# A change to a kernel

A Trainium2 kernel in raw Bass. Each change is traced through the code before it is run; then its result is given, and at the end why.

## The inputs

The reference program's inputs, by name, type and shape:

~~~text
x: float32 [16, 128, 128]
ctx_1024: float32 [16, 128, 128]
L0_xattn_Wq: float32 [16, 128, 64]
L0_xattn_Wk: float32 [16, 128, 64]
L0_xattn_Wv: float32 [16, 128, 64]
L0_xattn_Wo: float32 [1024, 128]
L0_ffn_w_gate: float32 [352, 128]
L0_ffn_w_up: float32 [352, 128]
L0_ffn_w_down: float32 [128, 352]
L1_xattn_Wq: float32 [128, 1024]
L1_xattn_Wk: float32 [128, 1024]
L1_xattn_Wv: float32 [128, 1024]
L1_xattn_Wk_ip: float32 [128, 1024]
L1_xattn_Wv_ip: float32 [128, 1024]
L1_xattn_Wo: float32 [1024, 128]
L1_xattn_bo: float32 [128]
L1_ffn_rw1: float32 [128, 512]
L1_ffn_rb1: float32 [512]
L1_ffn_rw2: float32 [512, 8]
L1_ffn_rb2: float32 [8]
L1_ffn_w1: float32 [8, 128, 512]
L1_ffn_b1: float32 [8, 512]
L1_ffn_w2: float32 [8, 512, 128]
L1_ffn_b2: float32 [8, 128]
~~~

## The kernel

This version passes the check below. Parts that the changes do not touch are left out, as marked.

~~~python
from contextlib import ExitStack
import concourse.bass as bass
from concourse import mybir
ALU = mybir.AluOpType
ACT = mybir.ActivationFunctionType
AX_X = mybir.AxisListType.X
F32 = mybir.dt.float32
F32R = mybir.dt.float32r
I32 = mybir.dt.int32
U32 = mybir.dt.uint32
P = 128
B, S, D = 16, 128, 128
H, HD = 16, 64
INNER = H * HD
PAIR = 2
GROUPS = B // PAIR
HB = 4
BLOCKS = H // HB
STEPS = BLOCKS * 2
TILES = HB * HD // P
TEXT = 77
FF = 352
FT = [(0, 128), (128, 128), (256, FF - 256)]
QB = 16
E, HID, TOPK = 8, 512, 2
KT_HID = HID // P
QUAD = 4
# ... lines 28 to 31 left out
EXPONENT = 0x7F800000
# ... lines 33 to 37 left out
def build_program(nc, x, ctx_in, L0_Wq, L0_Wk, L0_Wv, L0_Wo, w_gate, w_up, w_down,
# ... lines 39 to 43 left out
    def sbuf(name, shape, dt=F32, mem=None):
# ... lines 45 to 47 left out
    with keep:
# ... lines 49 to 60 left out
        fz = sbuf("fz", [P, PAIR, D])
# ... lines 62 to 82 left out
        NQ = PAIR * FF
        q_xn = sbuf("q_xn", [P, NQ], F32, mem)
        q_c = sbuf("q_c", [P, NQ], F32, mem)
        q_scale = [sbuf(f"q_scale{i}", [P, 3, NQ // QB], F32, mem) for i in range(2)]
        fx = sbuf("fx", [P, PAIR, D], F32, mem)
        fy = sbuf("fy", [P, PAIR, D], F32, mem)
        fqT_hi = sbuf("fqT_hi", [P, PAIR, S], F32R, mem)
        fqT_lo = sbuf("fqT_lo", [P, PAIR, S], F32R, mem)
# ... lines 91 to 144 left out
        pf = psum_banks(["pf0", "pf1"], mem)
# ... lines 146 to 169 left out
        class Chain:
            def __init__(self, eng, name):
                self.eng, self.sem, self.n = eng, sem(name), 0
            def rebase(self, n):
                self.n = n
            def mark(self, ins):
                ins.then_inc(self.sem, 1)
                self.n = self.n + 1
            def need(self):
                self.eng.wait_ge(self.sem, self.n)
            def link(self, ins):
                ins.then_inc(self.sem, 1)
                self.n = self.n + 1
                self.eng.wait_ge(self.sem, self.n)
        def wait_pos(eng, s, n):
            if not isinstance(n, int) or n > 0:
                eng.wait_ge(s, n)
        def norm_sems(l):
            return {k: sem(f"norm{l}_{k}") for k in ("stats", "rstd", "xn", "xnT", "hi", "lo")}
        NS = {0: norm_sems(0)}
        norm_chain = [sem("norm0_chain")]
        def norm_stats(dve, l):
# ... lines 192 to 200 left out
            nc.vector.tensor_scalar(rstd[:, :], mean_var[:, :, 1], EPS, None, ALU.add).then_inc(NS[l]["stats"], 1)
        def norm_low(dve, l):
            with dve.Fori(0, QUADS // 2) as r:
                for j in range(2):
                    q = 2 * r + j
                    dve.wait_ge(NS[l]["hi"], q + 1)
                    nc.vector.tensor_tensor(xnT_lo[:, bass.ds(q * QUAD, QUAD), :],
                                            pn[j][:, :].rearrange("p (b s) -> p b s", b=QUAD),
                                            xnT_hi[:, bass.ds(q * QUAD, QUAD), :].bitcast(F32),
                                            ALU.subtract).then_inc(NS[l]["lo"], 1)
        def norm_gpsimd(pool, l):
# ... lines 212 to 214 left out
            nc.gpsimd.tensor_tensor(shift[:, :], mean_var[:, :, 0], rstd[:, :], ALU.mult).then_inc(NS[l]["rstd"], 1)
            pool.wait_ge(NS[l]["rstd"], 2)
            nc.gpsimd.tensor_scalar(shift[:, :], shift[:, :], -1.0, None, ALU.mult).then_inc(NS[l]["rstd"], 1)
        def norm_scalar(act, l):
            act.wait_ge(NS[l]["rstd"], 3)
            with act.Fori(0, QUADS // 2) as r:
                for j in range(2):
# ... lines 222 to 226 left out
                    ins.then_inc(NS[l]["xn"], 1)
                for j in range(2):
                    q = 2 * r + j
                    act.wait_ge(NS[l]["xnT"], q + 1)
                    nc.scalar.activation(xnT_hi[:, bass.ds(q * QUAD, QUAD), :],
                                         pn[j][:, :].rearrange("p (b s) -> p b s", b=QUAD),
                                         ACT.Copy).then_inc(NS[l]["hi"], 1)
        def norm_tensor(pe, l):
            def quad(q, j):
                pe.wait_ge(NS[l]["xn"], q + 1)
# ... lines 237 to 242 left out
            with pe.Fori(1, QUADS // 2) as r:
                for j in range(2):
                    quad(2 * r + j, j)
        SS = {k: sem(k) for k in
              ("scores_ready", "masked", "shifted", "exp_ready", "sums_ready", "probs_ready", "pT_ready",
               "pT_copied", "heads_ready", "heads_copied", "out_ready", "x_updated", "q_ready", "k_ready",
               "v_ready", "q_copied", "k_copied", "v_copied", "ctx_staged", "max_ready", "sum_ready",
               "w_quant", "wT_ready", "w_hi", "w_lo", "centerA", "msA", "rstdA", "xq", "tA", "hiA", "loA", "gate",
               "tanh", "gate_read", "up", "h", "hq", "hT", "hT_copied", "down", "x_ffn", "centerC", "msC", "rstdC", "xnC",
               "tC", "hiC", "loC", "centerD", "msD", "rstdD", "xnD", "tD", "hiD", "loD")}
        NG = 2 * GROUPS
# ... lines 254 to 258 left out
            return l0_hi[:, i, :], l0_lo[:, i, :]
        WQ = [l0w(0), l1w("Wq")]
        WK = [[l0w(1)], [l1w("Wk"), l1w("Wk_ip")]]
        WV = [[l0w(2)], [l1w("Wv"), l1w("Wv_ip")]]
# ... lines 263 to 287 stand in the diff
        def three_pass(pe, psum, w, w_cols, act_hi, act_lo, start=True, stop=True):
            hi, lo = w
            nc.tensor.matmul(psum, lo[:, w_cols], act_hi, start=start, stop=False)
            nc.tensor.matmul(psum, hi[:, w_cols], act_lo, start=False, stop=False)
            return nc.tensor.matmul(psum, hi[:, w_cols], act_hi, start=False, stop=stop)
        def trunk_tensor(pe):
# ... lines 294 to 310 left out
            def project_v(m, G, hb, lay, last):
                if hb == 0:
                    pe.wait_ge(SS["ctx_staged"], G + 1)
# ... lines 314 to 316 left out
                for bb in range(PAIR):
                    dst = bank[:, bb * 256:(bb + 1) * 256]
                    n = 0
                    for i, (w_hi, w_lo) in enumerate(WV[lay]):
                        for st, w in ((st_lo, w_hi), (st_hi, w_lo), (st_hi, w_hi)):
                            ins = nc.tensor.matmul(dst, st[i][:, bb, :], w[:, cols], start=(n == 0),
# ... lines 323 to 325 left out
            def weights_slot(s):
                if s in (3, 5):
                    i = s // 2 - 1
                    pe.wait_ge(SS["w_quant"], i + 1)
                    for t, (r0, rn) in enumerate(FT):
                        ins = nc.tensor.transpose(pf[i][:, r0:r0 + rn], fw_raw[0:rn, i, t, :], ident[0:rn, 0:rn])
                    ins.then_inc(SS["wT_ready"], 1)
                if s == 7:
                    pe.wait_ge(SS["w_quant"], 3)
                    pe.wait_ge(SS["w_lo"], 1)
# ... lines 336 to 356 stand in the diff
                if s == 3 and c is not None:
                    pe.wait_ge(SS["hT_copied"], PAIR * (c + 1))
                    for b in range(PAIR):
                        for t, (r0, rn) in enumerate(FT):
                            ins = nc.tensor.matmul(pf[1][:, b * D:(b + 1) * D], hqT[0:rn, b, t, :], dnT[0:rn, t, :],
                                                   start=(t == 0), stop=(t == len(FT) - 1))
                    ins.then_inc(SS["down"], 1)
                if s in (4, 6) and a is not None:
                    i = s // 2 - 2
                    if i == 0:
# ... lines 367 to 373 stand in the diff
                        dst = pf[b][:, 0:FF]
                        nc.tensor.matmul(dst, fqT_lo[:, b, :], guT_hi[:, i, :], start=True, stop=False)
                        nc.tensor.matmul(dst, fqT_hi[:, b, :], guT_lo[:, i, :], start=False, stop=False)
                        ins = nc.tensor.matmul(dst, fqT_hi[:, b, :], guT_hi[:, i, :], start=False, stop=True)
                    ins.then_inc(SS["gate"] if i == 0 else SS["up"], 1)
                if s == 5 and c is not None:
                    pe.wait_ge(SS["xnC"], c + 1)
                    if a is not None:
                        pe.wait_ge(SS["gate_read"], a + 1)
                    for b in range(PAIR):
                        ins = nc.tensor.transpose(pf[1][:, b * S:(b + 1) * S], fy[:, b, :], ident[:, :])
                    ins.then_inc(SS["tC"], 1)
                if s == 7 and d is not None:
                    pe.wait_ge(SS["xnD"], d + 1)
                    if a is not None:
                        pe.wait_ge(SS["h"], a + 1)
                    wait_pos(pe, SS["loD"], d)
                    for b in range(PAIR):
                        ins = nc.tensor.transpose(pf[0][:, b * S:(b + 1) * S], fz[:, b, :], ident[:, :])
                    ins.then_inc(SS["tD"], 1)
            def step(G, g, s, lay, prev, first=False, last=False, nxt=None, f=None):
                n = G * STEPS + s
                nxt = lay if nxt is None else nxt
                if s < STEPS:
                    hb, par = s // 2, s % 2
                    m = G * BLOCKS + hb
# ... lines 400 to 404 left out
                    rows = slice(HD * par, HD * par + HD)
                    for t in range(TILES):
                        for bb in range(PAIR):
                            j = t * PAIR + bb
# ... lines 409 to 415 stand in the diff
                        project_v(m, G, hb, lay, last and hb == BLOCKS - 1)
                    elif hb + 1 < BLOCKS:
                        project_q(m + 1, g, hb + 1, lay)
                        project_k(m + 1, g, hb + 1, lay)
                    elif not last:
                        if nxt != lay:
                            pe.wait_ge(s_split1, 2 * GROUPS)
                        if nxt == 1:
                            pe.wait_ge(SS["loC"], 1 if nxt != lay else g + 2)
                        project_q(m + 1, 0 if nxt != lay else g + 1, 0, nxt)
# ... lines 426 to 432 stand in the diff
                    wait_pos(pe, SS["pT_copied"], n - 2)
                    for j in range(HB):
                        ins = nc.tensor.transpose(ps_pT[:, j * S:(j + 1) * S], probs[s % 2][:, j, :], ident[:, :])
                    ins.then_inc(SS["pT_ready"], 1)
                if s % 2 == 0 and (s >= 4 or not first) and s < STEPS + 4:
                    mr = G * BLOCKS + (s - 4) // 2
# ... lines 439 to 451 left out
                if s % 2 == 1 and (s >= 5 or not first) and s < STEPS + 4:
                    mr = G * BLOCKS + (s - 5) // 2
# ... lines 454 to 457 left out
                    if with_bias:
                        nc.tensor.matmul(ps_heads[:, 0:PAIR * D], ones_row[:, :], bo2[:, :, :],
                                         start=True, stop=False, skip_group_check=True)
                    for bb in range(PAIR):
                        for t in range(TILES):
                            ins = nc.tensor.matmul(ps_heads[:, bb * D:(bb + 1) * D], headsT[:, bb, t, :],
# ... lines 464 to 469 left out
            trunk(pe, step)
        def trunk_scalar(act):
            def copy_qk(m, hb):
                act.wait_ge(SS["q_ready"], m + 1)
                nc.scalar.activation(QT[hb % 2][:, :, :, :].rearrange("p t b s -> p (t b s)"),
                                     ps_proj[(3 * hb + 1) % 2][:, :], ACT.Copy,
                                     scale=float(HD) ** -0.5).then_inc(SS["q_copied"], 1)
                act.wait_ge(SS["k_ready"], m + 1)
                nc.scalar.activation(KT[hb % 2][:, :, :, :],
                                     ps_proj[(3 * hb) % 2][:, :].rearrange("p (t s b) -> p t b s", t=TILES, b=PAIR),
                                     ACT.Copy).then_inc(SS["k_copied"], 1)
            def weights_slot(s):
                if s in (3, 5):
                    i = s // 2 - 1
                    act.wait_ge(SS["wT_ready"], i + 1)
                    nc.scalar.activation(guT_hi[:, i, :], pf[i][:, 0:FF], ACT.Copy).then_inc(SS["w_hi"], 1)
                if s == 7:
                    act.wait_ge(SS["wT_ready"], 3)
                    for t, (r0, rn) in enumerate(FT):
                        ins = nc.scalar.activation(dnT[0:rn, t, :], pf[0][0:rn, t * P:(t + 1) * P], ACT.Copy)
                    ins.then_inc(SS["w_hi"], 1)
            def mean_square(g, which, src, name):
                act.wait_ge(SS["center" + name], g + 1)
                wait_pos(act, SS["rstd" + name], 2 * g - 1)
                for b in range(PAIR):
                    ins = nc.scalar.activation(fsq[:, b, :], src[:, b, :], ACT.Square, scale=float(D) ** -0.5,
                                               accum_out=fms[:, which, b:b + 1])
                ins.then_inc(SS["ms" + name], 1)
            def high(g, bank, name):
                act.wait_ge(SS["t" + name], g + 1)
# ... lines 500 to 508 stand in the diff
                        if b == 0:
                            wait_pos(act, SS["down"], c)
                        nc.scalar.activation(hqT[:, b, 0:2, :].rearrange("p t s -> p (t s)"),
# ... lines 512 to 534 stand in the diff
                n = G * STEPS + s
                if s < STEPS:
                    hb, par = s // 2, s % 2
                    m = G * BLOCKS + hb
                    if par == 0 and (hb + 1 < BLOCKS or not last):
                        copy_qk(m + 1, (hb + 1) % BLOCKS)
                    if par == 1:
                        act.wait_ge(SS["v_ready"], m + 1)
# ... lines 543 to 555 stand in the diff
                    nc.scalar.activation(probsT[(s - 2) % 4][:, :, :].rearrange("p h s -> p (h s)"),
                                         ps_pT[:, :], ACT.Copy).then_inc(SS["pT_copied"], 1)
                if s % 2 == 0 and (s >= 4 or not first) and s < STEPS + 4:
                    mr = G * BLOCKS + (s - 4) // 2
                    act.wait_ge(SS["heads_ready"], mr + 1)
# ... lines 561 to 568 stand in the diff
        def trunk_vector(dve):
            chain, count = Chain(dve, "t_chain"), {}
            def update_x(mr, g):
# ... lines 572 to 574 left out
                nc.vector.tensor_tensor(xs, ps_heads[:, 0:PAIR * D].rearrange("p (b d) -> p b d", b=PAIR), xs,
                                        ALU.add).then_inc(SS["x_updated"], 1)
            def over_keys(v, width):
                return v.rearrange("p (h a) -> p h a", a=1).broadcast_to([P, HB, width])
            def bc_d(v):
                return v.rearrange("p (b a) -> p b a", a=1).broadcast_to([P, PAIR, D])
            def bc_q(v):
                return v.rearrange("p (n a) -> p n a", a=1).broadcast_to([P, v.shape[-1], QB])
            def blocks(t, n):
                return t[:, 0:n].rearrange("p (n q) -> p n q", q=QB)
            def q_max(qs, src, n):
                chain.mark(nc.vector.tensor_reduce(qs[:, 2, 0:n // QB], src, AX_X, ALU.max,
                                                   apply_absolute_value=True))
            def q_inverse(qs, n):
                sc, inv, amax = (qs[:, i, 0:n // QB] for i in range(3))
                chain.need()
                chain.mark(nc.vector.tensor_scalar(sc, amax, 1.0 / 6.0, 1e-12, ALU.mult, ALU.max))
                chain.need()
# ... lines 593 to 617 stand in the diff
                    if stage == 0 and i == 0:
                        dve.wait_ge(s_fw, 16 * 5)
                    if stage == 2 and i > 0:
                        dve.wait_ge(SS["w_quant"], i)
                    n = FF if i == 2 else len(FT) * P
                    src = dw_raw[:, :] if i == 2 else fw_raw[:, i, :, :].rearrange("p t n -> p (t n)")
                    v, qs = src.rearrange("p (n q) -> p n q", q=QB), q_scale[i % 2]
                    if stage == 0:
                        q_max(qs, v, n)
# ... lines 627 to 642 stand in the diff
                    nc.vector.tensor_tensor(guT_lo[:, i, :], pf[i][:, 0:FF], guT_hi[:, i, :].bitcast(F32),
                                            ALU.subtract).then_inc(SS["w_lo"], 1)
            def row_sums(which, xs):
                chain.mark(nc.vector.tensor_reduce(fmean[:, which, :], xs, AX_X, ALU.add))
            def center(which, dst, xs, name):
                chain.need()
                nc.vector.scalar_tensor_tensor(out=dst[:, :, :], in0=bc_d(fmean[:, which, :]), scalar=-1.0 / D,
                                               in1=xs, op0=ALU.mult, op1=ALU.add).then_inc(SS["center" + name], 1)
            def scale_rows(g, which, dst, name):
                dve.wait_ge(SS["rstd" + name], 2 * g + 2)
                return nc.vector.tensor_tensor(dst[:, :, :], dst[:, :, :], bc_d(frstd[:, which, :]), ALU.mult)
            def low(g, bank, name):
                dve.wait_ge(SS["hi" + name], g + 1)
                nc.vector.tensor_tensor(xnT_lo[:, bass.ds(g * PAIR, PAIR), :],
                                        bank[:, 0:PAIR * S].rearrange("p (b s) -> p b s", b=PAIR),
                                        xnT_hi[:, bass.ds(g * PAIR, PAIR), :].bitcast(F32),
                                        ALU.subtract).then_inc(SS["lo" + name], 1)
# ... lines 660 to 718 stand in the diff
                        dve.wait_ge(SS["x_updated"], (GROUPS + d + 1) * BLOCKS)
                    if at == (5, 1):
# ... lines 721 to 727 stand in the diff
                if a is not None:
                    if at == (4, 3):
                        dve.wait_ge(SS["tanh"], a + 1)
                        for b in range(PAIR):
# ... lines 732 to 754 stand in the diff
                    if first:
                        weights_slot(s, i)
                    slot(s % STEPS, i, **f)
                if s == 0:
                    if isinstance(G, int) and G == GROUPS + 1:
                        count["before"] = chain.n
# ... lines 761 to 768 stand in the diff
                    else:
                        update_x(G * BLOCKS + (s - 6) // 2, GROUPS - 1 if prev != lay else g - 1)
                if s < STEPS:
# ... lines 772 to 774 left out
                    src = ps_scores[s % 2][:, :].rearrange("p (h s) -> p h s", h=HB)
                    if lay == 0:
                        nc.vector.tensor_tensor(sc[:, :, :], src,
                                                causal[:, :].rearrange("p (a s) -> p a s", a=1).broadcast_to([P, HB, S]),
                                                ALU.add).then_inc(SS["masked"], 1)
                        dve.wait_ge(SS["masked"], n + 1)
                        src = sc[:, :, :]
                    for i, (k0, k1) in enumerate(SEGS[lay]):
                        ins = nc.vector.tensor_reduce(neg_max[:, s % 4, i, :], src[:, :, k0:k1], AX_X, ALU.max,
                                                      negate=True)
                    ins.then_inc(SS["max_ready"], 1)
                part(0)
                p4, before = (s - 1) % 4, prev if s == 0 else lay
                if (s >= 1 or not first) and s - 1 < STEPS:
                    dve.wait_ge(SS["exp_ready"], n)
                    for i, (k0, k1) in enumerate(SEGS[before]):
                        ins = nc.vector.tensor_reduce(sums[:, p4, i, :], scores[p4][:, :, k0:k1], AX_X, ALU.add)
                    ins.then_inc(SS["sum_ready"], 1)
                part(1)
                if s < STEPS:
                    dve.wait_ge(SS["max_ready"], n + 1)
                    for i, (k0, k1) in enumerate(SEGS[lay]):
                        ins = nc.vector.tensor_tensor(sc[:, :, k0:k1], src[:, :, k0:k1],
                                                      over_keys(neg_max[:, s % 4, i, :], k1 - k0), ALU.add)
                    ins.then_inc(SS["shifted"], 1)
                if (s >= 1 or not first) and s - 1 < STEPS:
# ... lines 801 to 803 left out
                part(2)
                part(3)
            trunk(dve, step)
        def trunk_gpsimd(pool):
            def stage(G, g, lay):
                for i, (k0, k1) in enumerate(SEGS[lay]):
                    for st, src in ((st_hi, ctxT_hi), (st_lo, ctxT_lo)):
                        ins = nc.gpsimd.tensor_copy(st[i][:, :, k0:k1],
                                                    src[:, bass.ds(g, 1), k0:k1, :].rearrange("p g s b -> p (g b) s"))
                ins.then_inc(SS["ctx_staged"], 1)
            def rstd_of(g, which, name):
                pool.wait_ge(SS["ms" + name], g + 1)
                nc.gpsimd.tensor_tensor(frstd[:, which, :], fms[:, which, :], eps_sb[:, :],
                                        ALU.add).then_inc(SS["rstd" + name], 1)
# ... lines 818 to 827 stand in the diff
            def step(G, g, s, lay, prev, first=False, last=False, nxt=None, f=None):
                n = G * STEPS + s
                nxt = lay if nxt is None else nxt
                slot(s % STEPS, **f)
                if (s >= 1 or not first) and s - 1 < STEPS:
                    r = (s - 1) % 4
                    pool.wait_ge(SS["sums_ready"], n)
                    wait_pos(pool, SS["pT_ready"], n - 2)
                    for i, (k0, k1) in enumerate(SEGS[prev if s == 0 else lay]):
                        ins = nc.gpsimd.tensor_tensor(probs[(s - 1) % 2][:, :, k0:k1], scores[r][:, :, k0:k1],
                                                      rsums[:, r, i, :].rearrange("p (h a) -> p h a", a=1)
                                                      .broadcast_to([P, HB, k1 - k0]), ALU.mult)
                    ins.then_inc(SS["probs_ready"], 1)
                if lay == 0:
                    hi, lo, loaded, n_loads, split, per = l1_hi, l1_lo, s_big1, 5, s_split1, L1_COLS // GROUPS
                else:
                    hi, lo, loaded, n_loads, split, per = moe_hi, moe_lo, s_bigm, 2, s_splitm, MOE_COLS // GROUPS
                s_copy, s_low = ((1, 3), (5, 6))[lay]
                if s == s_copy:
                    if isinstance(g, int) and g == 0:
                        pool.wait_ge(loaded, 16 * n_loads)
                        if lay == 1:
                            pool.wait_ge(SS["x_updated"], GROUPS * BLOCKS)
                    cols = bass.ds(g * per, per)
                    nc.gpsimd.tensor_copy(hi[:, cols], big_raw[:, cols]).then_inc(split, 1)
                if s == s_low:
                    cols = bass.ds(g * per, per)
                    pool.wait_ge(split, 2 * g + 1)
                    nc.gpsimd.tensor_tensor(lo[:, cols], big_raw[:, cols], hi[:, cols].bitcast(F32),
                                            ALU.subtract).then_inc(split, 1)
                if s == STEPS - 1 and not last:
                    pool.wait_ge(SS["v_ready"], (G + 1) * BLOCKS)
                    if nxt != lay:
                        for st in (st_hi, st_lo):
                            nc.gpsimd.memset(st[0][:, :, TEXT:S].bitcast(F32), 0.0)
                            nc.gpsimd.memset(st[1][:, :, 0:TEXT].bitcast(F32), 0.0)
                    stage(G + 1, 0 if nxt != lay else g + 1, nxt)
            stage(0, 0, 0)
            trunk(pool, step)
# ... lines 867 to 872 left out
        def moe_tensor(pe):
            pe.wait_ge(s_splitm, 2 * GROUPS)
# ... lines 875 to 890 left out
            with pe.Fori(1, QUADS) as q:
                router(q)
            pe.wait_ge(s_w2, 16)
            def experts(q):
# ... lines 895 to 900 left out
                def second(e, k):
# ... lines 902 to 904 left out
                    for b in range(QUAD):
                        ins = nc.tensor.matmul(pm_y[e % 2][:, b * D:(b + 1) * D], hidT[k][:, b, :],
# ... lines 907 to 926 left out
        def moe_scalar(act):
# ... lines 928 to 930 left out
            nc.scalar.activation(biasT[:, :], pm_b[:, 0:nb], ACT.Copy).then_inc(MS["bias_copied"], 1)
# ... lines 932 to 945 left out
            def experts(q):
                for e in range(E):
# ... lines 948 to 954 left out
                    if e == 0:
                        act.wait_ge(MS["gT"], q + 1)
                        wait_pos(act, MS["b2y"], q)
                        nc.scalar.activation(gatesT[:, :, :].rearrange("e b s -> e (b s)"), pm_b[0:E, :],
                                             ACT.Copy).then_inc(MS["gT_copied"], 1)
# ... lines 960 to 962 left out
        def moe_vector(dve):
            with dve.Fori(0, QUADS) as q:
                dve.wait_ge(MS["lg"], q + 1)
                lq = logits[:, bass.ds(q * QUAD, QUAD), :]
                nc.vector.tensor_tensor(lq, pm_l[:, 0:QUAD * E].rearrange("p (b e) -> p b e", b=QUAD),
                                        rb2_bc[:, :].rearrange("p (a e) -> p a e", a=1).broadcast_to([P, QUAD, E]),
                                        ALU.add).then_inc(MS["lg_copied"], 1)
# ... lines 970 to 974 left out
            nc.vector.tensor_tensor(gate_p[:, 0, :], top_val[:, :, 1], top_val[:, :, 0],
                                    ALU.subtract).then_inc(MS["dif"], 1)
# ... lines 977 to 982 left out
            chain = Chain(dve, "m_chain")
# ... lines 984 to 995 left out
            nc.vector.tensor_tensor(gates[:, :, :], pick[:, 0, :, :], pick[:, 1, :, :],
                                    ALU.add).then_inc(MS["gates"], 1)
            dve.wait_ge(MS["gates"], 1)
            def experts(q):
# ... lines 1000 to 1014 left out
                xq = x_sb[:, bass.ds(q * QUAD, QUAD), :]
                nc.vector.tensor_tensor(xq, pm_l[:, :].rearrange("p (b d) -> p b d", b=QUAD), xq,
                                        ALU.add).then_inc(MS["x_b2"], 1)
# ... lines 1018 to 1031 left out
        def setup_scalar(act):
            for i in range(3):
                act.wait_ge(s_w0[i], 16)
                nc.scalar.activation(l0_hi[:, i, :], w_raw[i][:, :], ACT.Copy).then_inc(s_split0_hi, 1)
            for q in range(QUADS):
                act.wait_ge(s_ctxp, q + 1)
                nc.scalar.activation(ctx_view(ctxT_hi, q), ctx_psum(q), ACT.Copy).then_inc(s_ctx_hi, 1)
        def setup_vector(dve):
            for i in range(3):
                dve.wait_ge(s_split0_hi, i + 1)
                nc.vector.tensor_tensor(l0_lo[:, i, :], w_raw[i][:, :], l0_hi[:, i, :].bitcast(F32),
                                        ALU.subtract).then_inc(s_split0_lo, 1)
            for q in range(QUADS):
                dve.wait_ge(s_ctx_hi, q + 1)
                nc.vector.tensor_tensor(ctx_view(ctxT_lo, q), ctx_psum(q), ctx_view(ctxT_hi, q).bitcast(F32),
                                        ALU.subtract).then_inc(s_ctx_lo, 1)
        block = keep.enter_context(nc.Block())
        @block.sync
        def _(sp):
# ... lines 1051 to 1071 left out
            sp.wait_ge(s_split1, 2 * GROUPS)
# ... lines 1073 to 1075 left out
            sp.wait_ge(SS["loC"], GROUPS)
# ... lines 1077 to 1112 left out
        def _(pe):
# ... lines 1114 to 1120 left out
            pe.wait_ge(SS["loD"], GROUPS)
# ... lines 1122 to 1153 left out
~~~

## The check

Each version is built for the chip and then run in the instruction-level simulator with its race detector on. The run must end, and the outputs must be finite and agree with the reference within bounds. A version can fail by a data race, a semaphore race, a deadlock, NaN or inf, wrong values, a read of memory that it has not written, or a refusal by the build. The simulator fills memory that was never written with NaN and refuses most reads of bytes that still belong to an earlier tile.

## Change 1, to the kernel above

~~~diff
--- before.py
+++ after.py
@@ -263,25 +263,25 @@
         def groups_of(G, g):
             if isinstance(G, int):
                 return {k: v if 0 <= v < GROUPS else None
-                        for k, v in (("a", G - GROUPS + 2), ("c", G - GROUPS + 1), ("d", G - GROUPS - 1))}
-            return {"a": g + 2, "c": g + 1, "d": g - 1}
+                        for k, v in (("n", G - GROUPS + 3), ("a", G - GROUPS + 2), ("c", G - GROUPS + 1), ("d", G - GROUPS - 1))}
+            return {"n": g + 3, "a": g + 2, "c": g + 1, "d": g - 1}
         def trunk(eng, step):
             for s in range(STEPS):
                 step(0, 0, s, 0, 0, first=True, f=groups_of(0, 0))
-            with eng.Fori(1, GROUPS - 2) as g:
+            with eng.Fori(1, GROUPS - 3) as g:
                 for s in range(STEPS):
-                    step(g, g, s, 0, 0, f={"a": None, "c": None, "d": None})
-            for G in (GROUPS - 2, GROUPS - 1):
+                    step(g, g, s, 0, 0, f={"n": None, "a": None, "c": None, "d": None})
+            for G in range(GROUPS - 3, GROUPS):
                 for s in range(STEPS):
                     step(G, G, s, 0, 0, nxt=G // (GROUPS - 1), f=groups_of(G, G))
             for s in range(STEPS):
                 step(GROUPS, 0, s, 1, 0, f=groups_of(GROUPS, 0))
             for s in range(STEPS):
                 step(GROUPS + 1, 1, s, 1, 1, f=groups_of(GROUPS + 1, 1))
-            with eng.Fori(2, GROUPS - 2) as g:
+            with eng.Fori(2, GROUPS - 3) as g:
                 for s in range(STEPS):
                     step(g + GROUPS, g, s, 1, 1, f=groups_of(g + GROUPS, g))
-            for G in (NG - 2, NG - 1):
+            for G in range(NG - 3, NG):
                 for s in range(STEPS if G < NG - 1 else 2 * STEPS):
                     f = groups_of(G if s < STEPS else NG, 0)
                     step(G, G - GROUPS, s, 1, 1, last=G == NG - 1, f=f)
@@ -336,21 +336,23 @@
                     for t, (r0, rn) in enumerate(FT):
                         ins = nc.tensor.transpose(pf[0][0:rn, t * P:(t + 1) * P], dw_raw[:, r0:r0 + rn], ident[:, :])
                     ins.then_inc(SS["wT_ready"], 1)
-            def slot(s, a, c, d):
+            def slot(s, n, a, c, d):
                 if s == 2 and c is not None:
                     pe.wait_ge(SS["hq"], c + 1)
-                    wait_pos(pe, SS["loD"], c - 2)
+                    if a is not None:
+                        pe.wait_ge(SS["loA"], a + 1)
                     for b in range(PAIR):
                         for t, (r0, rn) in enumerate(FT):
                             ins = nc.tensor.transpose(pf[b][0:rn, t * S:(t + 1) * S], silu_h[:, b, r0:r0 + rn],
                                                       ident[:, :])
                         ins.then_inc(SS["hT"], 1)
-                if s == 3 and a is not None:
+                if s == 0 and a is not None:
                     pe.wait_ge(SS["xq"], a + 1)
                     if isinstance(a, int) and a == 0:
                         pe.wait_ge(SS["w_lo"], 2)
                         pe.wait_ge(SS["w_hi"], 3)
-                    wait_pos(pe, SS["hT_copied"], PAIR * a)
+                    wait_pos(pe, SS["h"], a)
+                    wait_pos(pe, SS["loD"], a - 2)
                     for b in range(PAIR):
                         ins = nc.tensor.transpose(pf[0][:, b * S:(b + 1) * S], fx[:, b, :], ident[:, :])
                     ins.then_inc(SS["tA"], 1)
@@ -367,7 +369,6 @@
                         pe.wait_ge(SS["loA"], a + 1)
                         wait_pos(pe, SS["x_ffn"], a)
                     else:
-                        pe.wait_ge(SS["tanh"], a + 1)
                         pe.wait_ge(SS["gate_read"], a + 1)
                         wait_pos(pe, SS["loC"], a)
                     for b in range(PAIR):
@@ -409,7 +410,7 @@
                             ins = nc.tensor.matmul(ps_scores[par][:, j * S:(j + 1) * S], QT[hb % 2][rows, t, bb, :],
                                                    KT[hb % 2][rows, t, bb, :], start=True, stop=True)
                     ins.then_inc(SS["scores_ready"], 1)
-                if s % STEPS == 2:
+                if s % STEPS not in (0, 7):
                     slot(s % STEPS, **f)
                 if s < STEPS:
                     if par == 1:
@@ -426,7 +427,7 @@
                         project_k(m + 1, 0 if nxt != lay else g + 1, 0, nxt)
                 if first:
                     weights_slot(s)
-                if s % STEPS != 2:
+                if s % STEPS in (0, 7):
                     slot(s % STEPS, **f)
                 if (s >= 2 or not first) and s - 2 < STEPS:
                     pe.wait_ge(SS["probs_ready"], n - 1)
@@ -500,9 +501,21 @@
                 nc.scalar.activation(xnT_hi[:, bass.ds(g * PAIR, PAIR), :],
                                      bank[:, 0:PAIR * S].rearrange("p (b s) -> p b s", b=PAIR),
                                      ACT.Copy).then_inc(SS["hi" + name], 1)
-            def slot(s, a, c, d):
+            def early_slot(s, n, a, c, d):
+                if s == 2 and n is not None:
+                    mean_square(n, 0, fx, "A")
+                if s == 4 and c is not None:
+                    mean_square(c, 1, fy, "C")
+                if s == 5 and c is not None:
+                    high(c, pf[1], "C")
+                if s == 6 and d is not None:
+                    mean_square(d, 2, fz, "D")
+            def slot(s, n, a, c, d):
                 if s == 0 and a is not None:
-                    mean_square(a, 0, fx, "A")
+                    act.wait_ge(SS["tA"], a + 1)
+                    wait_pos(act, SS["up"], a)
+                    nc.scalar.activation(fqT_hi[:, :, :].rearrange("p b s -> p (b s)"), pf[0][:, 0:PAIR * S],
+                                         ACT.Copy).then_inc(SS["hiA"], 1)
                 if s == 2 and c is not None:
                     for b in range(PAIR):
                         act.wait_ge(SS["hT"], PAIR * c + b + 1)
@@ -512,23 +525,12 @@
                                              pf[b][:, 0:2 * S], ACT.Copy)
                         nc.scalar.activation(hqT[0:FT[2][1], b, 2, :], pf[b][0:FT[2][1], 2 * S:3 * S],
                                              ACT.Copy).then_inc(SS["hT_copied"], 1)
-                if s == 3 and a is not None:
-                    act.wait_ge(SS["tA"], a + 1)
-                    wait_pos(act, SS["up"], a)
-                    nc.scalar.activation(fqT_hi[:, :, :].rearrange("p b s -> p (b s)"), pf[0][:, 0:PAIR * S],
-                                         ACT.Copy).then_inc(SS["hiA"], 1)
-                if s == 4 and c is not None:
-                    mean_square(c, 1, fy, "C")
                 if s == 4 and a is not None:
                     act.wait_ge(SS["gate"], a + 1)
                     wait_pos(act, SS["h"], a)
                     for b in range(PAIR):
                         ins = nc.scalar.activation(silu_h[:, b, :], pf[b][:, 0:FF], ACT.Tanh, scale=0.5)
                     ins.then_inc(SS["tanh"], 1)
-                if s == 5 and c is not None:
-                    high(c, pf[1], "C")
-                if s == 5 and d is not None:
-                    mean_square(d, 2, fz, "D")
                 if s == 7 and d is not None:
                     high(d, pf[0], "D")
             def step(G, g, s, lay, prev, first=False, last=False, nxt=None, f=None):
@@ -543,13 +545,14 @@
                         wait_pos(act, SS["heads_ready"], m - 1)
                         nc.scalar.activation(V[hb % 2][:, :, :].rearrange("p b d -> p (b d)"),
                                              ps_proj[(3 * hb) % 2][:, :], ACT.Copy).then_inc(SS["v_copied"], 1)
+                early_slot(s % STEPS, **f)
+                if s < STEPS:
                     act.wait_ge(SS["shifted"], n + 1)
                     nc.scalar.activation(scores[s % 4][:, :, :], scores[s % 4][:, :, :],
                                          ACT.Exp).then_inc(SS["exp_ready"], 1)
                 if first:
                     weights_slot(s)
-                if s % STEPS not in (0, 5):
-                    slot(s % STEPS, **f)
+                slot(s % STEPS, **f)
                 if (s >= 2 or not first) and s - 2 < STEPS:
                     act.wait_ge(SS["pT_ready"], n - 1)
                     wait_pos(act, SS["heads_ready"], G * BLOCKS + (s - 6) // 2 + 1)
@@ -561,8 +564,6 @@
                     wait_pos(act, SS["out_ready"], mr)
                     nc.scalar.activation(headsT[:, :, :, :].rearrange("p b t s -> p (b t s)"),
                                          ps_heads[:, :], ACT.Copy).then_inc(SS["heads_copied"], 1)
-                if s % STEPS in (0, 5):
-                    slot(s % STEPS, **f)
             nc.scalar.preload_act_table(ACT.Exp)
             copy_qk(0, 0)
             trunk(act, step)
@@ -593,25 +594,25 @@
                 chain.mark(nc.vector.tensor_scalar(amax, sc, 1.0 + 2.0 ** -23, None, ALU.mult))
                 chain.need()
                 chain.mark(nc.vector.reciprocal(inv, amax))
-            def q_divide(qs, src, n):
+            def q_divide(qs, dst, src):
                 chain.need()
-                chain.mark(nc.vector.tensor_tensor(blocks(q_xn, n), src, bc_q(qs[:, 1, 0:n // QB]), ALU.mult))
-            def q_exponent(n):
+                chain.mark(nc.vector.tensor_tensor(dst, src, bc_q(qs[:, 1, 0:src.shape[1]]), ALU.mult))
+            def q_exponent(xn, n):
                 chain.need()
-                chain.mark(nc.vector.tensor_scalar(q_c[:, 0:n].bitcast(I32), q_xn[:, 0:n].bitcast(I32), EXPONENT,
+                chain.mark(nc.vector.tensor_scalar(q_c[:, 0:n].bitcast(I32), xn[:, 0:n].bitcast(I32), EXPONENT,
                                                    None, ALU.bitwise_and))
             def q_magic(n):
                 chain.need()
                 chain.mark(nc.vector.tensor_scalar(q_c[:, 0:n], q_c[:, 0:n], 1.0, MAGIC, ALU.max, ALU.mult))
-            def q_round(n):
+            def q_round(xn, n):
                 chain.need()
-                chain.mark(nc.vector.tensor_tensor(q_xn[:, 0:n], q_xn[:, 0:n], q_c[:, 0:n], ALU.add))
-            def q_back(n):
+                chain.mark(nc.vector.tensor_tensor(xn[:, 0:n], xn[:, 0:n], q_c[:, 0:n], ALU.add))
+            def q_back(xn, n):
                 chain.need()
-                chain.mark(nc.vector.tensor_tensor(q_xn[:, 0:n], q_xn[:, 0:n], q_c[:, 0:n], ALU.subtract))
-            def q_scaled(qs, dst, n):
+                chain.mark(nc.vector.tensor_tensor(xn[:, 0:n], xn[:, 0:n], q_c[:, 0:n], ALU.subtract))
+            def q_scaled(qs, dst, src):
                 chain.need()
-                return nc.vector.tensor_tensor(dst, blocks(q_xn, n), bc_q(qs[:, 0, 0:n // QB]), ALU.mult)
+                return nc.vector.tensor_tensor(dst, src, bc_q(qs[:, 0, 0:src.shape[1]]), ALU.mult)
             def weights_slot(s, part):
                 i, stage = divmod(4 * s + part - 4, 7)
                 if s >= 1 and i < 3:
@@ -627,16 +628,16 @@
                     if stage == 1:
                         q_inverse(qs, n)
                     if stage == 2:
-                        q_divide(qs, v, n)
+                        q_divide(qs, v, v)
                     if stage == 3:
-                        q_exponent(n)
+                        q_exponent(src, n)
                         q_magic(n)
                     if stage == 4:
-                        q_round(n)
+                        q_round(src, n)
                     if stage == 5:
-                        q_back(n)
+                        q_back(src, n)
                     if stage == 6:
-                        q_scaled(qs, v, n).then_inc(SS["w_quant"], 1)
+                        q_scaled(qs, v, v).then_inc(SS["w_quant"], 1)
                 if (s, part) in ((4, 2), (6, 2)):
                     i = s // 2 - 2
                     dve.wait_ge(SS["w_hi"], i + 1)
@@ -660,59 +661,65 @@
             def x_of(g):
                 return x_sb[:, bass.ds(g * PAIR, PAIR), :]
             NX, NH = PAIR * D, PAIR * FF
+            fx_flat = fx[:, :, :].rearrange("p b d -> p (b d)")
             fxv = fx[:, :, :].rearrange("p b (n q) -> p (b n) q", q=QB)
             hv = silu_h[:, :, :].rearrange("p b (n q) -> p (b n) q", q=QB)
-            def slot(s, part, a, c, d):
+            def slot(s, part, n, a, c, d):
                 at = (s, part)
+                if n is not None:
+                    if at == (1, 2):
+                        row_sums(0, x_of(n))
+                    if at == (1, 3):
+                        if a is not None:
+                            dve.wait_ge(SS["tA"], a + 1)
+                        center(0, fx, x_of(n), "A")
+                    if at == (3, 0):
+                        chain.mark(scale_rows(n, 0, fx, "A"))
+                    if at == (3, 1):
+                        chain.need()
+                        q_max(q_scale[0], fxv, NX)
+                    if at == (3, 2):
+                        q_inverse(q_scale[0], NX)
+                    if at == (3, 3):
+                        q_divide(q_scale[0], fxv, fxv)
+                    if at == (4, 0):
+                        q_exponent(fx_flat, NX)
+                    if at == (4, 2):
+                        q_magic(NX)
+                    if at == (4, 3):
+                        q_round(fx_flat, NX)
+                    if at == (5, 0):
+                        q_back(fx_flat, NX)
+                    if at == (5, 2):
+                        q_scaled(q_scale[0], fxv, fxv).then_inc(SS["xq"], 1)
                 if c is not None:
                     if at == (0, 0):
-                        q_round(NH)
+                        q_exponent(q_xn, NH)
+                        q_magic(NH)
                     if at == (0, 2):
-                        q_back(NH)
+                        q_round(q_xn, NH)
                     if at == (1, 0):
-                        q_scaled(q_scale[1], hv, NH).then_inc(SS["hq"], 1)
-                if a is not None:
-                    if at == (0, 1):
-                        row_sums(0, x_of(a))
-                    if at == (0, 3):
-                        center(0, fx, x_of(a), "A")
+                        q_back(q_xn, NH)
                     if at == (1, 1):
-                        chain.mark(scale_rows(a, 0, fx, "A"))
-                    if at == (1, 2):
-                        chain.need()
-                        q_max(q_scale[0], fxv, NX)
-                    if at == (1, 3):
-                        q_inverse(q_scale[0], NX)
-                    if at == (2, 0):
-                        if c is not None:
-                            dve.wait_ge(SS["hq"], c + 1)
-                        q_divide(q_scale[0], fxv, NX)
-                    if at == (2, 1):
-                        q_exponent(NX)
-                    if at == (2, 2):
-                        q_magic(NX)
-                        q_round(NX)
-                    if at == (2, 3):
-                        q_back(NX)
-                        q_scaled(q_scale[0], fxv, NX).then_inc(SS["xq"], 1)
-                    if at == (3, 3):
-                        dve.wait_ge(SS["hiA"], a + 1)
-                        nc.vector.tensor_tensor(fqT_lo[:, :, :],
-                                                pf[0][:, 0:PAIR * S].rearrange("p (b s) -> p b s", b=PAIR),
-                                                fqT_hi[:, :, :].bitcast(F32), ALU.subtract).then_inc(SS["loA"], 1)
+                        q_scaled(q_scale[1], hv, blocks(q_xn, NH)).then_inc(SS["hq"], 1)
+                if a is not None and at == (0, 3):
+                    dve.wait_ge(SS["hiA"], a + 1)
+                    nc.vector.tensor_tensor(fqT_lo[:, :, :],
+                                            pf[0][:, 0:PAIR * S].rearrange("p (b s) -> p b s", b=PAIR),
+                                            fqT_hi[:, :, :].bitcast(F32), ALU.subtract).then_inc(SS["loA"], 1)
                 if c is not None:
-                    if at == (3, 3):
+                    if at == (3, 1):
                         dve.wait_ge(SS["down"], c + 1)
                         nc.vector.tensor_tensor(x_of(c), pf[1][:, 0:PAIR * D].rearrange("p (b d) -> p b d", b=PAIR),
                                                 x_of(c), ALU.add).then_inc(SS["x_ffn"], 1)
+                    if at == (3, 2):
                         dve.wait_ge(SS["x_ffn"], c + 1)
-                    if at == (4, 0):
+                    if at == (3, 3):
                         row_sums(1, x_of(c))
-                    if at == (4, 1):
                         center(1, fy, x_of(c), "C")
-                    if at == (5, 0):
+                    if at == (4, 2):
                         scale_rows(c, 1, fy, "C").then_inc(SS["xnC"], 1)
-                    if at == (5, 3):
+                    if at == (5, 1):
                         low(c, pf[1], "C")
                 if d is not None:
                     if at == (4, 3):
@@ -721,7 +728,7 @@
                         row_sums(2, x_of(d))
                     if at == (5, 2):
                         center(2, fz, x_of(d), "D")
-                    if at == (6, 1):
+                    if at == (6, 3):
                         scale_rows(d, 2, fz, "D").then_inc(SS["xnD"], 1)
                     if at == (7, 3):
                         low(d, pf[0], "D")
@@ -732,23 +739,21 @@
                             ins = nc.vector.scalar_tensor_tensor(out=silu_h[:, b, :], in0=silu_h[:, b, :], scalar=1.0,
                                                                  in1=pf[b][:, 0:FF], op0=ALU.add, op1=ALU.mult)
                         ins.then_inc(SS["gate_read"], 1)
-                    if at == (6, 3):
+                    if at == (6, 2):
                         dve.wait_ge(SS["up"], a + 1)
                         dve.wait_ge(SS["gate_read"], a + 1)
                         for b in range(PAIR):
                             ins = nc.vector.scalar_tensor_tensor(out=silu_h[:, b, :], in0=silu_h[:, b, :], scalar=0.5,
                                                                  in1=pf[b][:, 0:FF], op0=ALU.mult, op1=ALU.mult)
                         ins.then_inc(SS["h"], 1)
+                    if at == (6, 3):
                         dve.wait_ge(SS["h"], a + 1)
                     if at == (7, 0):
                         q_max(q_scale[1], hv, NH)
                     if at == (7, 1):
                         q_inverse(q_scale[1], NH)
-                        q_divide(q_scale[1], hv, NH)
                     if at == (7, 2):
-                        q_exponent(NH)
-                    if at == (7, 3):
-                        q_magic(NH)
+                        q_divide(q_scale[1], blocks(q_xn, NH), hv)
             def step(G, g, s, lay, prev, first=False, last=False, nxt=None, f=None):
                 n = G * STEPS + s
                 def part(i):
@@ -761,8 +766,8 @@
                     if not isinstance(G, int) and lay == 1:
                         count["first"], count["round"] = chain.n, chain.n - count["before"]
                         chain.rebase((g - 2) * count["round"] + count["first"])
-                    if isinstance(G, int) and G == NG - 2:
-                        chain.rebase(count["first"] + (GROUPS - 4) * count["round"])
+                    if isinstance(G, int) and G == NG - 3:
+                        chain.rebase(count["first"] + (GROUPS - 5) * count["round"])
                 if s % 2 == 0 and (s >= 6 or not first) and s < STEPS + 5:
                     if s >= 6:
                         update_x(G * BLOCKS + (s - 6) // 2, g)
@@ -818,10 +823,10 @@
                 pool.wait_ge(SS["rstd" + name], 2 * g + 1)
                 nc.gpsimd.tensor_tensor(frstd[:, which, :], frstd[:, which, :], minus_half[:, 0:PAIR],
                                         ALU.pow).then_inc(SS["rstd" + name], 1)
-            def slot(s, a, c, d):
-                if s == 1 and a is not None:
-                    rstd_of(a, 0, "A")
-                if s == 5 and c is not None:
+            def slot(s, n, a, c, d):
+                if s == 2 and n is not None:
+                    rstd_of(n, 0, "A")
+                if s == 4 and c is not None:
                     rstd_of(c, 1, "C")
                 if s == 6 and d is not None:
                     rstd_of(d, 2, "D")
~~~

### Trace

**Step 1. Hunks.**
- `groups_of`/`trunk`: adds key `n` = G-5 (GROUPS = 16/2 = 8, STEPS = 8). Layer-0 loop becomes G = 1..4, with 5..7 unrolled. Layer-1 loop becomes g = 2..4 (G = 10..12), with 13..15 unrolled.
- PE `slot`: hT (step 2) waits `loA` in place of `loD` c-2. tA moves from step 3 to step 0 and waits `h` a and `loD` a-2. The `tanh` wait before `up` is dropped.
- PE `step`: slots 0 and 7 run after the projections, the others before.
- ACT: new `early_slot` (mean squares, high C) placed before Exp; hiA moves to step 0.
- DVE quantizer helpers take the buffer; weights are quantized in place in `fw_raw`/`dw_raw`, activations in `fx`. `q_xn` is left to `silu_h`.
- DVE `slot`: fx work goes one round earlier, under `n`. loA moves to (0,3); C, D and h stages shift.
- DVE rebase: G = NG-3, GROUPS-5 rounds. Pool: rstd A at step 2 for `n`, rstd C at step 4.

**Step 2. Ranges and the chain count.** Values by G: G=5 n=0; G=6 n=1, a=0; G=7 n=2, a=1, c=0; G=8 n=3, a=2, c=1; G=9 n=4, a=3, c=2, d=0; G=12 n=7, a=6, c=5, d=3; G=13 n=8, so None, a=7. Every stage gets 0..7, the last d at G = NG. `count["round"]` is measured over G=9, where all four stages are live, as in G = 10..12. Three loop trips match `(GROUPS - 5)` = 3. The count is consistent.

**Step 3. In-place quantizing.** `q_divide(qs, v, v)` has shape [P, n/16, 16], so `src.shape[1]` is 24 or 22 for weights and 16 for `fxv`, matching the scale slices. Each of divide, exponent, magic, round and back does `chain.need()` first, and `q_scaled` ends in `w_quant` or `xq`. Every buffer was filled by the stage before it. `q_c` is used by c at (0,0)..(1,0) and by n at (4,0)..(5,0), with the chain between them.

The removed `dve.wait_ge(SS["hq"], c + 1)` guarded `q_xn`. The next `q_divide` into it is at (7,2), and (3,1) waits `down` c+1, which PE issues after waiting `hT_copied`, after `hq`. That removal is covered.

**Step 4. fx reuse.** `center(0, fx, x_of(n), "A")` at (1,3) overwrites fx. PE reads fx for a = n-1 in tA, and `dve.wait_ge(SS["tA"], a + 1)` precedes the center. At G=5 a is None and fx has no earlier transpose. `mean_square(n, 0, fx, "A")` waits `centerA` n+1, Pool waits `msA` n+1, and (3,0) waits `rstdA` 2n+2. No reader gets ahead of its writer.

**Step 5. PSUM banks pf0 and pf1, G = 6..8.** tA on pf[0] waits `h` a, so the previous `up` data has been read at (6,2). hT on both banks waits `hq` c+1, which follows h, and `loA` a+1, which follows the pf[0] read at (0,3). `down` on pf[1] waits `hT_copied`. `gate` waits `loA` and `x_ffn` a (c = a-1, added at (3,1)). tC on pf[1] waits `gate_read` a+1; `up` waits `gate_read` and `loC` a. The dropped `tanh` wait is implied, because DVE waits `tanh` before `gate_read`. No two engines are left unordered here.

**Step 6. The moved `loD` wait.** Old line, in PE step 2: `wait_pos(pe, SS["loD"], c - 2)`. With c = G-7 and d = G-9, c-2 = d, so it asked for the d groups of earlier rounds only. New line, in PE step 0: `wait_pos(pe, SS["loD"], a - 2)`. With a = G-6, a-2 = G-8 = d+1. Does it ask for the low part that the same round makes?

Before G=9 the value is a-2 = -2, -1, 0 for G = 6, 7, 8, so `wait_pos` emits nothing. At G=9, a=3 and the wait is `loD` >= 1.

`loD` is raised by `low(d, pf[0], "D")`, one increment per group, called at DVE (7,3) under `d is not None`. The first d is 0, at G=9 itself. So at G=9 step 0 the semaphore holds 0.

**Step 7. Can anything raise it while PE waits?** DVE (7,3) runs `dve.wait_ge(SS["hiD"], g + 1)` = 1. `hiD` comes from ACT `high(d, pf[0], "D")` at step 7, which waits `tD` >= 1. `tD` is raised by PE at `if s == 7 and d is not None`, in program order behind the wait in step 0 of the same G.

PE's own queue stops at that wait: the tA transposes carry it, and the Trainium skill page on TensorE lets only LDWEIGHTS be pulled ahead, while matmuls start and complete in program order. The tD transpose therefore cannot pass it. The cycle is PE step 0 → `loD` → DVE (7,3) → `hiD` → ACT step 7 → `tD` → PE step 7.

The other engines stall soon after. ACT `slot(0)` waits `tA` 4, DVE (0,3) waits `hiA` 4, and none of these waits has another source in the printed code.

**Step 8. Cross-check of the count.** PE also has `pe.wait_ge(SS["loD"], GROUPS)` before the MoE part, with 8 groups: one increment per group, as step 6 took it. An extra increment of `loD` is not shown anywhere and would break that total. The same off-by-one stands in the loop (g + 2 - 2 = g against d = g-1, which makes g), so it is not a lone first trip.

**Step 9. Remaining orders.** ACT `early_slot` 5 (high C) waits `tC`; PE slot 5 now precedes its projections and waits `xnC` from DVE (4,2) and `gate_read` from (4,3), both earlier. ACT early 4 waits `centerC` from (3,3), and early 6 waits `centerD` from (5,2). These close without a cycle. Some waits in lines 572-574 and 801-803 are left out; none of them can raise `loD`.

**Step 10. Weighing.** No race, stale read, illegal operand or wrong count was found for G = 0..8. The fault at G=9 holds on every schedule: PE needs `loD` >= 1 at step 0, and only PE's own step 7 leads to it. The forecast is a hang at the first round in which d exists.

Verdict before the run: it deadlocks (chance of passing: 3 in 100).

### Result

The version deadlocked.

~~~text
DeadlockException: Deadlock detected!
simulate(): machine quiescent with 10 timeline(s) still parked — deadlock:
  Core 0: PE waits for DVE, DVE waits for ACT, ACT waits for PE.
  The program has branches, so an instruction said to be still to come may never run.
  Core 0: PE is stuck at I-4212 (Matmult, kernel.py:357): loD (Sem182) is 0 and must be >= 1. DVE I-7972 (TensorTensor, kernel.py:657) would add 1, but comes 99 instructions after I-7814, where DVE is stuck; 5 more instructions would add to it.
  Core 0: DVE is stuck at I-7814 (TensorTensor, kernel.py:707): hiA (Sem157) is 3 and must be >= 4. ACT I-1463 (Activation, kernel.py:517) would add 1, but comes 1 instruction after I-1462, where ACT is stuck; 2 more instructions would add to it.
  Core 0: ACT is stuck at I-1462 (EventSemaphore, just before kernel.py:517): tA (Sem156) is 3 and must be >= 4. PE I-4213 (Matmult, kernel.py:357) would add 1, but comes 1 instruction after I-4212, where PE is stuck; 2 more instructions would add to it.
  Core 0: PL is stuck at I-393 (EventSemaphore, just before kernel.py:842): sums_ready (Sem131) is 72 and must be >= 73. DVE I-7830 (Reciprocal, kernel.py:807) would add 1, but comes 10 instructions after I-7814, where DVE is stuck; 39 more instructions would add to it.
  Core 0: SP is stuck at I-81 (DMACopy, kernel.py:1082): loC (Sem175) is 2 and must be >= 8. DVE I-7917 (TensorTe
~~~

## Trying a fix

Steps 6 and 7 found it: PE's I-4212 is the first tA transpose at G=9, a=3, whose `a - 2` gives loD >= 1 against 0. Earlier rounds supply only G-9 = a-3 increments, so the count must be `a - 3`; the printed tD wait already uses d.

~~~diff
--- before.py
+++ after.py
@@ -353,5 +353,5 @@
                         pe.wait_ge(SS["w_hi"], 3)
                     wait_pos(pe, SS["h"], a)
-                    wait_pos(pe, SS["loD"], a - 2)
+                    wait_pos(pe, SS["loD"], a - 3)
                     for b in range(PAIR):
                         ins = nc.tensor.transpose(pf[0][:, b * S:(b + 1) * S], fx[:, b, :], ident[:, :])
~~~

At G=9 no wait is emitted; at G=10 one increment is asked and d=0 has given it, and at G=13 four. The wait still covers the last read of pf[0] by the previous round's D. The risk is hT at G=14, where a is None: it is ordered after loD through hq, which DVE raises later in its queue. A race hidden behind the hang is possible but unlikely. Chance of passing: 89 in 100.

The patched version passed the check.

The run confirms that a count of `a - 3` ends the hang; the patched version was not run on a chip. The patch cures the fault and gives up no part of the change: it asks for the D groups of earlier rounds, as the old `c - 2` did. The hT transposes at G=14, with no `loD` wait, passed too.

## Why change 1 failed

The deciding rule comes from the order of the code: a wait may not ask for an increment that depends on a later instruction of its own queue. Before the change, `c - 2` kept these lines safe, because it equals d, the count that earlier rounds have already made. A chip would hang too (not run): the waits form a closed ring, and the Trainium skill page on TensorE lets only LDWEIGHTS move ahead of matmuls.

The trace in hindsight. The forecast was right, and steps 6 and 7 decided it; both hold. The message bears out the round and the engines that step 7 listed. Steps 3 to 5 and 9 examined the in-place quantizing, the reuse of `fx`, the pf0/pf1 orders and the moved C and D stages. The patched version keeps all of these and agrees in the simulator, which settles nothing about the chip. Step 9 noted left-out waits but did not rest the verdict on them.

To carry over. When a wait moves to another stage of a software pipeline and its count is rewritten from another stage's index, express the count in the producer's index. Compare it, at the first round where the producer exists, with the increments that can be made without any later instruction of the waiting queue; these may include increments of the same round.
